# A change to a kernel

A Trainium2 kernel in raw Bass. Each change is traced through the code before it is run; then its result is given, and at the end why.

## The inputs

From the reference program:

~~~python
kernel_name = 'mk_seq_preln_d1_jaxref_r4_b359d8'
~~~

The reference program's inputs, by name, type and shape:

~~~text
L0_attn_x: float32 [16, 512, 256]
L0_attn_W_attn: float32 [256, 768]
L0_attn_b_attn: float32 [768]
L0_attn_W_proj: float32 [256, 256]
L0_attn_b_proj: float32 [256]
L0_ffn_ln_scale: float32 [256]
L0_ffn_ln_bias: float32 [256]
L0_ffn_gate_w: float32 [8, 256]
L0_ffn_Wg: float32 [8, 256, 512]
L0_ffn_Wu: float32 [8, 256, 512]
L0_ffn_Wd: float32 [8, 512, 256]
L0_ffn_sWg: float32 [256, 512]
L0_ffn_sWu: float32 [256, 512]
L0_ffn_sWd: float32 [512, 256]
~~~

## The kernel

This version passes the check below. Parts that the changes do not touch are left out, as marked.

~~~python
from contextlib import ExitStack
import numpy as np
import concourse.bass as bass
from concourse import mybir
F32 = mybir.dt.float32
F32R = mybir.dt.float32r
F16 = mybir.dt.float16
BF16 = mybir.dt.bfloat16
I32 = mybir.dt.int32
ALU = mybir.AluOpType
ACT = mybir.ActivationFunctionType
AX_X = mybir.AxisListType.X
RMAX = bass.bass_isa.ReduceOp.max
P = 128
# ... lines 15 to 20 left out
ROWS_AHEAD = 4
class Count:
    def __init__(self, sem):
        self.sem, self.base, self.n = sem, 0, 0
    def link(self, engine, instruction):
        instruction.then_inc(self.sem, 1)
        self.n += 1
        engine.wait_ge(self.sem, self.base + self.n)
def some(value):
    return not isinstance(value, int) or value > 0
def build(nc, x, w_attn, b_attn, w_proj, b_proj, ln_scale, ln_bias, gate_w, Wg, Wu, Wd, sWg, sWu, sWd, rope, out):
    NTOK, C = x.shape
# ... lines 33 to 42 left out
    KR = 48
    E = Wg.shape[0]
    HID = Wg.shape[2]
# ... lines 46 to 51 stand in the diff
    def scratch(name, shape, dt):
        return nc.dram_tensor(name, shape, dt, kind="Internal").ap()
    x1_d = scratch("x1_d", (NTOK, C), F32)
    xhl_d = scratch("xhl_d", (NTOK + P, 2 * C), F16)
    tok_d = scratch("tok_d", (P * BLOCKS, 2), I32)
    qk_d = scratch("qk_d", (2, 2, 4, P, T), F16)
# ... lines 58 to 60 left out
    with ExitStack() as ctx:
        def sb(name, shape, dt):
            return ctx.enter_context(nc.sbuf_tensor(name, shape, dt))
        ctx_a = ctx.enter_context(ExitStack())
        def sb_a(name, shape, dt):
            return ctx_a.enter_context(nc.sbuf_tensor(name, shape, dt))
        def sem(name):
            return ctx.enter_context(nc.semaphore(name))
        pair_s = ctx.enter_context(nc.psum_tensor("pair_s", [P, 2, 512], F32))
        pair_t = ctx.enter_context(nc.psum_tensor("pair_t", [P, 2, 512], F32))
        bank = [pair_s[:, 0], pair_s[:, 1], pair_t[:, 0], pair_t[:, 1]]
        bank += [ctx.enter_context(nc.psum_tensor(f"bank{i}", [P, 512], F32)) for i in range(4, 8)]
        ps_s, ps_t, ps_o, ps_q, ps_m, ps_y = bank[0:2], bank[2:4], bank[4], bank[5], bank[6], bank[7]
        ident_h = sb("ident_h", [P, P], F16)
# ... lines 75 to 86 left out
        silu_s = sb("silu_s", [P, 2], F32)
        h_s = sb("h_s", [P, 2], F32)
# ... lines 89 to 139 left out
        wbuf = sb("wbuf", [P, (E + 1) * SLOT], F16)
        wraw = wbuf[:].bitcast(F32).rearrange("p (s n) -> p s n", s=E + 1)
        xrow = sb("xrow", [P, ROWS_AHEAD, 2 * C], F16)
        xt = sb("xt", [P, 2, 2 * CC, P], F16)
        sg = sb("sg", [P, 2, HID], F32)
# ... lines 145 to 150 stand in the diff
        lrow = spare[:, 0:4 * 4 * 2 * C].rearrange("p (a t n) -> p a t n", a=4, t=4)
        xtl = spare[:, 4 * 4 * 2 * C:4 * 4 * 2 * C + 2 * 2 * 2 * CC * P].rearrange(
            "p (a t c n) -> p a t c n", a=2, t=2, c=2 * CC)
        zero_h = sb("zero_h", [P, 2 * C], F16)
# ... lines 155 to 158 left out
        lg = sb("lg", [P, TILES, E], F32)
        lg2 = sb("lg2", [P, TILES, E], F32)
        tmp = sb("tmp", [P, TILES, E], F32)
        oh = sb("oh", [P, 2, TILES, E], F32)
        sel = sb("sel", [P, TILES, E], BF16)
        m12 = sb("m12", [P, 4, TILES], F32)
# ... lines 165 to 174 stand in the diff
        dest_i = sb("dest_i", [P, TILES, 2], I32)
        tok_w = sb("tok_w", [P, TILES, 2, 2], I32)
# ... lines 177 to 193 stand in the diff
                 "s_in max_done m_in m_done mrow_in t_in exp_done sel_done pv_in o_done "
                 "ot_in y_done yT_in yT_done pr_in x1_done xb_done "
                 "var_done rstd_done varb_done rstdb_done xf_done hi_done lo_done "
                 "x1_out0 x1_out1 xhl_out0 xhl_out1 dve_link pool_link "
                 "shw_in shsplit_done misc_in bconst row_in0 row_in1 rowg0 rowg1 rowg2 rowg3 x1t_in0 x1t_in1 w_exp "
                 "xT_in xt_done g_in sg_done u_in h_done hT_in hh_done hl_done yp_in y_out "
# ... lines 200 to 204 left out
        S = {n: sem(n) for n in names}
# ... lines 206 to 225 left out
        PROJ, PROJ_B = ((3, 3), (1, 1)), ((3, 4), (1, 1))
# ... lines 227 to 235 left out
        def half_lag(j, *tables):
            lag, before = head_lag(PROJ_B, j), PROJ_B[j]
            for table in tables:
                lag += table[j] < before
                before = table[j]
            assert lag < 2
            return lag
        STEPS = (X1, X1_STATS, X1_VARIANCE, RSTD_B, ROWS, HIGH, LOW, ROWS_OUT)
# ... lines 244 to 246 left out
        def halves_here(at, table, b, prev, prev2):
            before = STEPS[:[table is t for t in STEPS].index(True) + 1]
            return [(j, b - 1 - half_lag(j, *before)) for j in range(2)
                    if table[j] == at and (prev2 if half_lag(j, *before) else prev)]
        def batches(engine, body, link=None, links=0):
# ... lines 252 to 255 left out
            before = link.n if link else 0
# ... lines 257 to 270 left out
        row_gathered = [S[f"rowg{k}"] for k in range(ROWS_AHEAD)]
# ... lines 272 to 281 left out
        N_SH = TILES
        N_ALL = TILES + BLOCKS
        def shared_blocks(engine, body, beside=None, first=None, second=None, middle=None, link=None, links=0):
# ... lines 285 to 293 left out
            before = link.n if link else 0
# ... lines 295 to 315 left out
            for k in range(4):
                n = TILES - 4 + k
                body(n, n % 2, n // 2, True, False)
# ... lines 319 to 332 stand in the diff
                                                   None, ALU.bitwise_and))
            link.link(dve, nc.vector.reciprocal(inv[:, r], top[:, r]))
            link.link(dve, nc.vector.tensor_scalar(wsc[:, r], inv[:, r], 2.0 ** 14, None, ALU.mult))
# ... lines 336 to 344 left out
        MATS = ((WG, CC * HID), (WU, CC * HID), (WD, HC * C))
        block = ctx.enter_context(nc.Block())
        @block.sync
        def _(sp):
# ... lines 349 to 379 left out
            sp.dma_start(wa[0:1, 2, :], b_attn.unsqueeze(0)).then_inc(S["w_in"], 16)
            sp.dma_start(cs[:], rope.unsqueeze(0).broadcast_to([P, 2, 256])).then_inc(S["w_in"], 16)
            load_x(0, 0)
            load_x(1, 1)
            sp.dma_start(bvb[:], b_attn[2 * C:].unsqueeze(0).broadcast_to([P, C])).then_inc(S["const_in"], 16)
            sp.dma_start(bpb[:], b_proj.unsqueeze(0).broadcast_to([P, C])).then_inc(S["const_in"], 16)
# ... lines 386 to 464 left out
            def body(n, par, half, prev, with_logits):
                if not isinstance(n, int) or n < TILES - 2:
                    rows(n + 2, par)
                if not isinstance(n, int) or n < TILES - 1:
                    residual_rows(n + 1, 1 - par)
                if prev:
                    sp.wait_ge(S["y_out"], n)
                    sp.sem_inc(S["sp_passed"], 1)
                    sp.dma_start(out[bass.ds((n - 1) * P, P), :], ysb[:, 1 - par]).then_inc(y_stored[1 - par], 16)
                if with_logits:
                    logit_rows(2 * n + 4, 2 * par)
                    logit_rows(2 * n + 5, 2 * par + 1)
# ... lines 477 to 515 left out
        def _(pool):
# ... lines 517 to 611 left out
            nc.gpsimd.iota(no_tok[:, :, 0], [[0, BLOCKS]], base=NTOK, channel_multiplier=1).then_inc(S["bconst"], 1)
            nc.gpsimd.memset(ones_b[:], 1.0)
            nc.gpsimd.memset(zeros[:], 0.0)
            nc.gpsimd.iota(iota_e[:], [[1, E]], base=0, channel_multiplier=0, allow_small_or_imprecise_dtypes=True)
            nc.gpsimd.iota(iota_j[:], [[P, TILES]], base=0, channel_multiplier=0,
                           allow_small_or_imprecise_dtypes=True)
            for k in range(2):
                nc.gpsimd.iota(tok_w[:, :, k, 0], [[P, TILES]], base=0, channel_multiplier=1)
# ... lines 620 to 628 stand in the diff
            nc.gpsimd.tensor_tensor(rvar[:, 1], rvar[:, 0], rhalf[:], ALU.pow).then_inc(S["route_rstd"], 1)
            pool.wait_ge(S["zero_st"], 16)
            pool.wait_ge(S["slots_done"], 1)
# ... lines 632 to 645 left out
            pool.wait_ge(S["blk_done"], 1)
            def gather(k):
                used = N_SH + k - ROWS_AHEAD + 1
                pool.wait_ge(S["xT_in"], max(used, N_SH))
                pool.sem_inc(S["pool_passed"], 1)
                pool.indirect_dma_start(
                    out=xrow[:, k % ROWS_AHEAD], out_offset=None, in_=xhl_d,
                    in_offset=bass.IndirectOffsetOnAxis(ap=tok_rows[:, k, 0:1], axis=0),
                ).then_inc(row_gathered[k % ROWS_AHEAD], 16)
            def add(k):
                if k > 1:
# ... lines 657 to 664 stand in the diff
                pool.wait_ge(S["y_out"], N_SH + k + 1)
                pool.sem_inc(S["pool_passed"], 1)
                pool.indirect_dma_start(
# ... lines 668 to 681 stand in the diff
        def _(act):
            def normalise(n, par, t):
                if t == 0:
# ... lines 685 to 687 left out
                last = nc.scalar.activation(xn[:, t], x_in[:, par, t], ACT.Identity, bias=shift[:, t:t + 1],
                                            scale=rstd[:, t:t + 1])
                if t == NT - 1:
                    last.then_inc(S["xn_done"], 1)
            def xn_high(n, c, src=ps_q):
# ... lines 693 to 695 left out
                nc.scalar.copy(xh[:, c, :], src[:]).then_inc(S["xh_done"], 1)
# ... lines 697 to 716 left out
            def exponentials(G, u, half):
# ... lines 718 to 720 left out
                nc.scalar.activation(prob[:, half, u].rearrange("p a n -> p (a n)"),
                                     pair_t[:].rearrange("p a n -> p (a n)"), ACT.Exp,
                                     scale=exp_by).then_inc(S["exp_done"], 1)
# ... lines 724 to 735 left out
            def body(b, par, cur, prev, prev2, nxt, nxt2):
                for g in range(NG):
# ... lines 738 to 740 left out
                    for s in range(UN):
# ... lines 742 to 750 left out
                        if s == O_OUT and has2:
# ... lines 752 to 756 left out
                            nc.scalar.copy(o_t[:, opar, (g - 2) % 4, :], ps_o[:]).then_inc(S["o_done"], 1)
# ... lines 758 to 777 left out
                        if not cur and prev and (g, s) in PREP_HIGH:
                            m = PREP_HIGH.index((g, s))
                            off, n = MATS[m]
                            act.wait_ge(S["top_in"], 1)
                            nc.scalar.activation(wsh[:, off:off + n], shared_raw[:, off // 2:off // 2 + n], ACT.Copy,
                                                 scale=wsc[:, 1, m:m + 1]).then_inc(S["shsplit_done"], 1)
            batches(act, body)
            def take_pair(r):
# ... lines 786 to 788 left out
                nc.scalar.copy(xtl[:, 1].rearrange("p t c n -> p (t c n)"), ps_lx[1]).then_inc(S["lxt_done1"], 1)
            def silu(n, par, r):
                act.wait_ge(S["g_in"], n + 1)
                if some(n - 1):
                    act.wait_ge(S["h_done"], n - 1)
                nc.scalar.activation(sg[:, par], ps_g[:], ACT.Silu, scale=silu_s[:, r:r + 1]
                                     ).then_inc(S["sg_done"], 1)
            def high(n):
                act.wait_ge(S["hT_in"], n + 1)
                if some(n):
                    act.wait_ge(S["yp_in"], n)
                nc.scalar.copy(hth[:].rearrange("p c n -> p (c n)"), ps_h[:]).then_inc(S["hh_done"], 1)
# ... lines 801 to 807 left out
            def second(e, k):
                off, n = MATS[k]
                act.wait_ge(S["wlo_done"], 3 * e + 1)
                nc.scalar.activation(wbuf[:, bass.ds(e * SLOT + off, n)],
                                     wraw[:, bass.ds(e + 1, 1), off // 2:off // 2 + n],
                                     ACT.Copy, scale=wsc[:, 0, k:k + 1]).then_inc(S["whi_done"], 1)
            def beside(n):
                if n == EXP_AT:
                    act.wait_ge(S["exp_in"], 1)
                    nc.scalar.activation(tmp[:], tmp[:], ACT.Exp)
                    nc.scalar.activation(m12[:, 3], m12[:, 2], ACT.Exp).then_inc(S["exp_out"], 1)
            shared_blocks(act, shared, beside, second=second)
            high(N_SH - 1)
# ... lines 821 to 841 stand in the diff
            def stats(n, par, j):
                if j == 0:
                    dve.wait_ge(x_loaded[par], 8 * n + 16 - 8 * par)
# ... lines 845 to 850 left out
            def variance(n):
# ... lines 852 to 856 left out
                nc.vector.tensor_scalar(mv[:, :, 1], mv[:, :, 1], EPS, None,
                                        ALU.add).then_inc(S["var_done"], 1)
            def input_shift(n):
                dve.wait_ge(S["rstd_done"], n + 1)
                nc.vector.scalar_tensor_tensor(out=shift[:], in0=mv[:, :, 0], scalar=-1.0, in1=rstd[:],
                                               op0=ALU.mult, op1=ALU.mult).then_inc(S["shift_done"], 1)
            def xn_low(n, c, src=ps_q):
                dve.wait_ge(S["xh_done"], 2 * n + c + 1)
                nc.vector.tensor_tensor(xl[:, c, :], src[:], xh[:, c, :].bitcast(F32),
                                        ALU.subtract).then_inc(S["xl_done"], 1)
            def qk_low(n, i, src=ps_q):
                dve.wait_ge(S["qkh_done"], 4 * n + i + 1)
                nc.vector.scalar_tensor_tensor(out=qkl[:, i, :], in0=src[:], scalar=bcol[:, i:i + 1],
                                               in1=qkh[:, i, :], op0=ALU.add,
                                               op1=ALU.subtract).then_inc(S["qkl_done"], 1)
# ... lines 872 to 881 left out
            def prologue():
# ... lines 883 to 922 left out
                nc.vector.tensor_tensor(wal[:], wa[:, 0:2, :], wah[:].bitcast(F32),
                                        ALU.subtract).then_inc(S["scales_done"], 1)
# ... lines 925 to 998 left out
            def low(bp, j):
                k = 2 * bp + j
                dve.wait_ge(S["hi_done"], k + 1)
                nc.vector.scalar_tensor_tensor(out=xhl[:, j, :, 1, :], in0=xf[:], scalar=X_SCALE,
                                               in1=xhl[:, j, :, 0, :], op0=ALU.mult,
                                               op1=ALU.subtract).then_inc(S["lo_done"], 1)
# ... lines 1005 to 1031 left out
            def prepare_low(m):
                off, n = MATS[m]
                dve.wait_ge(S["shsplit_done"], m + 1)
                nc.vector.scalar_tensor_tensor(out=wsh[:, off + n:off + 2 * n],
                                               in0=shared_raw[:, off // 2:off // 2 + n],
                                               scalar=wsc[:, 1, m:m + 1], in1=wsh[:, off:off + n],
                                               op0=ALU.mult, op1=ALU.subtract).then_inc(S["gprep"], 1)
# ... lines 1039 to 1089 left out
            def per_expert(v):
                return v.unsqueeze(1).broadcast_to([P, TILES, E])
            def step(instruction):
                link.link(dve, instruction)
# ... lines 1094 to 1112 left out
            def choose():
                V.tensor_tensor(sel[:], oh[:, 0], oh[:, 1], ALU.add).then_inc(S["sel_ready"], 1)
                step(V.tensor_tensor(tmp[:], lg[:], per_tile(m12[:, 0]), ALU.subtract))
                V.tensor_tensor(m12[:, 2], m12[:, 1], m12[:, 0], ALU.subtract).then_inc(S["exp_in"], 1)
# ... lines 1117 to 1127 left out
            def count():
                dve.wait_ge(S["ranks_in"], 1)
                totals = ps_r[1][:].rearrange("p (t e) -> p e t", e=E)
                for e in range(E):
                    last = V.tensor_tensor_scan(out=incl[:, e], data0=totals[:, e], data1=zeros[:], initial=0.0,
                                                op0=ALU.add, op1=ALU.add)
                step(last)
            def count_blocks():
# ... lines 1136 to 1150 stand in the diff
                    step(V.tensor_reduce(slot_f[:, k], lg2[:], AX_X, ALU.add))
                step(V.tensor_copy(slot_i[:], slot_f[:]))
                V.tensor_scalar(row_i[:, 0], slot_i[:], P - 1, None, ALU.bitwise_and)
                step(V.tensor_scalar(row_i[:, 1], slot_i[:], 7, None, ALU.logical_shift_right))
# ... lines 1155 to 1175 stand in the diff
            dve.wait_ge(S["bconst"], 2)
            step(V.tensor_scalar(rvar[:, 0], var_all[:], EPS, None, ALU.add))
            step(V.reciprocal(rvar[:, 1], rvar[:, 0]))
            step(V.tensor_tensor(rvar[:, 0], rvar[:, 1], var_all[:], ALU.mult))
            V.tensor_scalar(rvar[:, 0], rvar[:, 0], EPS, None, ALU.add).then_inc(S["route_var"], 1)
# ... lines 1181 to 1186 left out
            def take_rows(n, par):
                dve.wait_ge(S["xT_in"], n + 1)
                if some(n - 1):
                    dve.wait_ge(S["u_in"], n - 1)
                nc.vector.tensor_copy(xt[:, par].rearrange("p c n -> p (c n)"), ps_x16[:, 0:2 * C]
                                      ).then_inc(S["xt_done"], 1)
            def low(n):
                dve.wait_ge(S["hh_done"], n + 1)
                nc.vector.tensor_tensor(htl[:].rearrange("p c n -> p (c n)"), ps_h[:],
                                        hth[:].rearrange("p c n -> p (c n)"),
                                        ALU.subtract).then_inc(S["hl_done"], 1)
            def hidden(n, par, r):
                dve.wait_ge(S["u_in"], n + 1)
                dve.wait_ge(S["sg_done"], n + 1)
                if some(n):
                    dve.wait_ge(S["hT_in"], n)
                nc.vector.scalar_tensor_tensor(out=hb[:], in0=ps_u[:], scalar=h_s[:, r:r + 1], in1=sg[:, par],
                                               op0=ALU.mult, op1=ALU.mult).then_inc(S["h_done"], 1)
            def result(n, par, half):
                dve.wait_ge(S["yp_in"], n + 1)
                if some(16 * half):
                    dve.wait_ge(y_stored[par], 16 * half)
                dve.wait_ge(x1_loaded[par], 16 * half + 16)
                nc.vector.scalar_tensor_tensor(out=ysb[:, par], in0=ps_z[:, 0:C], scalar=y_s[:, 1:2],
                                               in1=x1t[:, par], op0=ALU.mult, op1=ALU.add
                                               ).then_inc(S["y_out"], 1)
# ... lines 1213 to 1224 left out
            def first(e, k):
                dve.wait_ge(S["w_exp"], 48 * e + 48)
                off, n = MATS[k]
# ... lines 1228 to 1233 left out
            def second(e, k):
                off, n = MATS[k]
                dve.wait_ge(S["whi_done"], 3 * e + k + 1)
                nc.vector.scalar_tensor_tensor(
                    out=wbuf[:, bass.ds(e * SLOT + (off + n), n)],
                    in0=wraw[:, bass.ds(e + 1, 1), off // 2:off // 2 + n].rearrange("p o n -> p (o n)"),
                    scalar=wsc[:, 0, k:k + 1], in1=wbuf[:, bass.ds(e * SLOT + off, n)],
                    op0=ALU.mult, op1=ALU.subtract).then_inc(S["wlo_done"], 1)
            take_rows(0, 0)
            def middle():
                dve.wait_ge(S["topped"], 2)
# ... lines 1245 to 1251 stand in the diff
            shared_blocks(dve, shared, beside, first, second, middle, link, 12)
            low(N_SH - 1)
            result(N_SH - 1, (N_SH - 1) % 2, (N_SH - 1) // 2)
# ... lines 1255 to 1269 stand in the diff
                pe.wait_ge(S["xn_done"], n + 1)
                if out is None:
                    out = ps_q
# ... lines 1273 to 1279 left out
            def products(out, pairs):
                n = 3 * len(pairs)
                i = 0
                for (lh, ll), (rh, rl) in pairs:
                    for a, m in ((lh, rh), (lh, rl), (ll, rh)):
                        last = nc.tensor.matmul(out, a, m, start=(i == 0), stop=(i == n - 1))
                        i += 1
                return last
            def project_qk(n, i, out=None):
# ... lines 1289 to 1294 left out
                col = 256 * (i % 2) + P * (i // 2)
# ... lines 1296 to 1310 left out
            def prologue():
# ... lines 1312 to 1315 left out
                for i in range(4):
                    col = 256 * (i % 2) + P * (i // 2)
# ... lines 1318 to 1484 left out
            def transpose_pair(n, par, p):
# ... lines 1486 to 1490 left out
                for t in range(2):
                    for c in range(2 * CC):
                        at = P * (2 * CC * t + c)
# ... lines 1494 to 1504 left out
            def weights(w, off, k, n, size):
                if w is None:
                    return wsh[:, off + k * n:off + (k + 1) * n], wsh[:, off + size + k * n:off + size + (k + 1) * n]
                return (wbuf[:, bass.ds(w + (off + k * n), n)], wbuf[:, bass.ds(w + (off + size + k * n), n)])
            def transpose_rows(n, slot, arrived, count):
                pe.wait_ge(arrived[slot], 16 * count + 16)
                if some(n):
                    pe.wait_ge(S["xt_done"], n)
                for c in range(2 * CC):
                    last = nc.tensor.transpose(ps_x16[:, P * c:P * (c + 1)], xrow[:, slot, P * c:P * (c + 1)],
                                               ident_h[:])
                last.then_inc(S["xT_in"], 1)
            def x_pair(par, c):
                return xt[:, par, c, :], xt[:, par, CC + c, :]
            def gate(n, par, w):
                pe.wait_ge(S["xt_done"], n + 1)
                if some(n):
                    pe.wait_ge(S["sg_done"], n)
                products(ps_g[:], [(x_pair(par, c), weights(w, WG, c, HID, CC * HID)) for c in range(CC)]
                         ).then_inc(S["g_in"], 1)
            def up(n, par, w):
                if some(n):
                    pe.wait_ge(S["h_done"], n)
                products(ps_u[:], [(x_pair(par, c), weights(w, WU, c, HID, CC * HID)) for c in range(CC)]
                         ).then_inc(S["u_in"], 1)
            def transpose_hidden(n):
                pe.wait_ge(S["h_done"], n + 1)
                if some(n):
                    pe.wait_ge(S["hl_done"], n)
                for k in range(HC):
                    last = nc.tensor.transpose(ps_h[:, P * k:P * (k + 1)], hb[:, P * k:P * (k + 1)], ident[:])
                last.then_inc(S["hT_in"], 1)
            def down(n, w):
                pe.wait_ge(S["hl_done"], n + 1)
                if some(n):
                    pe.wait_ge(S["y_out"], n)
                products(ps_z[:, 0:C], [((hth[:, k, :], htl[:, k, :]), weights(w, WD, k, C, HC * C))
                                        for k in range(HC)]).then_inc(S["yp_in"], 1)
# ... lines 1543 to 1576 left out
            transpose_hidden(N_SH - 1)
            down(N_SH - 1, None)
            pe.wait_ge(S["wlo_done"], 3 * E + 1)
            pe.wait_ge(S["blk_done"], 1)
            offset = [pe.alloc_register("offset_even"), pe.alloc_register("offset_odd")]
# ... lines 1582 to 1607 stand in the diff
    k = np.stack([np.cos(ang), np.sin(ang)]).astype(np.float32)
    return np.concatenate([k * np.float32(hd ** -0.5), k], axis=1)
INPUTS = ["L0_attn_x", "L0_attn_W_attn", "L0_attn_b_attn", "L0_attn_W_proj", "L0_attn_b_proj",
          "L0_ffn_ln_scale", "L0_ffn_ln_bias", "L0_ffn_gate_w", "L0_ffn_Wg", "L0_ffn_Wu", "L0_ffn_Wd",
          "L0_ffn_sWg", "L0_ffn_sWu", "L0_ffn_sWd"]
def kernel(**inputs):
# ... lines 1614 to 1619 left out
    gate = arrays["in_L0_ffn_gate_w"]
# ... lines 1621 to 1631 left out
~~~

## The check

Each version is built for the chip and then run in the instruction-level simulator with its race detector on. The run must end, and the outputs must be finite and agree with the reference within bounds. A version can fail by a data race, a semaphore race, a deadlock, NaN or inf, wrong values, a read of memory that it has not written, or a refusal by the build. The simulator fills memory that was never written with NaN and refuses most reads of bytes that still belong to an earlier tile. The race detector takes semaphore waits and drains, with what follows from them, as order. Queue order serves between TensorE's matmuls and transposes, except in the row-tile case below; on another engine it does not order a compute instruction's write after an earlier compute instruction's read, whatever the distance. It also counts as data races, when nothing orders them, two engines on one PSUM bank and 32-partition quadrant, reads included; two matmuls from different row tiles of one tiling mode into one bank and quadrant; and two Pool instructions in which different Q7 cores both read or both write the same 16 partitions, the cores being counted from each operand's start partition. A wait on an engine's compute instruction covers its earlier compute instructions. Most reads of SBUF or PSUM bytes last written under another tensor's name are refused, padding included.

## Change 1, to the kernel above

~~~diff
--- before.py
+++ after.py
@@ -46,6 +46,10 @@
     TILES = NTOK // P
     BLOCKS = (2 * NTOK + E * (P - 1)) // P
     BLOCKS += BLOCKS % 2
+    DBL = NTOK // P
+    SINGLE = BLOCKS - 2 * DBL
+    UNITS = DBL + SINGLE
+    assert SINGLE >= E and DBL % 2 == 0
     CC, HC = C // P, HID // P
     WG, WU, WD = 0, 2 * CC * HID, 4 * CC * HID
     SLOT = 4 * CC * HID + 2 * HC * C
@@ -145,6 +149,10 @@
         hb = sb("hb", [P, HID], F32)
         hth = sb("hth", [P, HC, P], F16)
         htl = sb("htl", [P, HC, P], F16)
+        xt2 = sb("xt2", [P, 2, 2 * CC, 2 * P], F16)
+        hb2 = sb("hb2", [P, 2, HID], F32)
+        hth2 = sb("hth2", [P, 2, HC, 2 * P], F16)
+        htl2 = sb("htl2", [P, 2, HC, 2 * P], F16)
         ysb = sb("ysb", [P, ROWS_AHEAD, C], F32)
         x1t = sb("x1t", [P, 2, C], F32)
         spare = wbuf[:, (E - 1) * SLOT:]
@@ -165,10 +173,12 @@
         rw = sb("rw", [P, 6, TILES], F32)
         iota_e = sb("iota_e", [P, E], F32)
         iota_j = sb("iota_j", [P, TILES], F32)
-        iota_b = sb("iota_b", [1, BLOCKS], F32)
+        iota_u = sb("iota_u", [1, UNITS], F32)
+        iota_s = sb("iota_s", [1, SINGLE], F32)
         incl = sb("incl", [P, E, TILES], F32)
         zeros = sb("zeros", [P, TILES], F32)
-        nblk = sb("nblk", [P, 4, E], F32)
+        nblk = sb("nblk", [P, 10, E], F32)
+        one_from = sb("one_from", [P, 1], F32)
         slot_f = sb("slot_f", [P, 2, TILES], F32)
         slot_i = sb("slot_i", [P, 2, TILES], I32)
         row_i = sb("row_i", [P, 3, 2, TILES], I32)
@@ -177,17 +187,22 @@
         tok_rows = sb("tok_rows", [P, BLOCKS, 2], I32)
         no_tok = sb("no_tok", [P, BLOCKS, 2], I32)
         row_w = sb("row_w", [P, BLOCKS], F32)
-        blk_cmp = sb("blk_cmp", [1, BLOCKS, E - 1], F32)
-        blk_f = sb("blk_f", [1, BLOCKS], F32)
-        blk_off = sb("blk_off", [1, BLOCKS], I32)
-        blk_new = sb("blk_new", [1, BLOCKS, E - 1], F32)
-        blk_first = sb("blk_first", [1, BLOCKS], F32)
-        blk_turn = sb("blk_turn", [1, BLOCKS], F32)
-        blk_wait = sb("blk_wait", [1, BLOCKS], I32)
+        unit_cmp = sb("unit_cmp", [1, UNITS, E - 1], F32)
+        unit_f = sb("unit_f", [1, UNITS], F32)
+        unit_off = sb("unit_off", [1, UNITS], I32)
+        one_cmp = sb("one_cmp", [1, SINGLE, E - 1], F32)
+        one_f = sb("one_f", [1, 3, SINGLE], F32)
+        spilt = sb("spilt", [1, 1], F32)
+        dbl_new = sb("dbl_new", [1, DBL, E - 1], F32)
+        dbl_first = sb("dbl_first", [1, DBL], F32)
+        blk_f = sb("blk_f", [1, DBL, 2], F32)
+        blk_turn = sb("blk_turn", [1, 2 * DBL], F32)
+        blk_wait = sb("blk_wait", [1, 2 * DBL], I32)
         ps_g, ps_u, ps_h, ps_x, ps_z, ps_l = bank[0], bank[1], bank[2], bank[3], bank[4], bank[5]
         ps_x16 = ps_x[:].bitcast(F16)
         ps_lx = [bank[k][:].bitcast(F16) for k in (6, 7)]
         ps_r = bank[6:8]
+        ps_gate, ps_up, ps_down = (bank[0], bank[2]), (bank[1], bank[5]), (bank[4], bank[6])
         names = ("k_filled const_in w_in x_in0 x_in1 res_in ops0 ops1 qks0 qks1 "
                  "pool_const attn_w qk_topped biascols scales_done "
                  "xn_done shift_done xnT_in xh_done xl_done qk_in qkh_done qkl_done v_in v_done "
@@ -319,14 +334,22 @@
                 if second:
                     for m in pieces[k]:
                         second(E - 2 + m // 3, m % 3)
-        def routed_blocks(engine, body):
-            for k in range(4):
-                body(N_SH + k, k, 0, k > 0, True)
-            with engine.Fori(1, BLOCKS // 4 - 1) as i:
-                for k in range(4):
-                    body(4 * i + (N_SH + k), k, i, True, True)
-            for k in range(4):
-                body(N_ALL - 4 + k, k, BLOCKS // 4 - 1, True, k < 3)
+        def unit_size(u):
+            return 0 if u < 0 or u >= UNITS else 2 if u < DBL else 1
+        def routed_units(engine, body):
+            for u in range(2):
+                body(u, 2 * u, 2 * u, 0, [unit_size(u + k) for k in (-2, -1, 0, 1)])
+            with engine.Fori(1, DBL // 2 - 1) as i:
+                for k in range(2):
+                    body(2 * i + k, 4 * i + 2 * k, 2 * k, i, [2, 2, 2, 2])
+            for u in range(DBL - 2, UNITS):
+                first = 2 * u if u < DBL else 2 * DBL + u - DBL
+                body(u, first, first % ROWS_AHEAD, first // ROWS_AHEAD, [unit_size(u + k) for k in (-2, -1, 0, 1)])
+        def slot_parity(u, slot):
+            return u % 2 if isinstance(u, int) else slot // 2
+        def slot_of(slot, turn, step):
+            at = slot + step
+            return at % ROWS_AHEAD, turn + at // ROWS_AHEAD
         def power_scale(dve, link, r):
             link.link(dve, nc.vector.tensor_scalar(top[:, r], top[:, r], 1e-9, None, ALU.max))
             link.link(dve, nc.vector.tensor_scalar(top[:, r].bitcast(I32), top[:, r].bitcast(I32), 0x7F800000,
@@ -620,9 +643,13 @@
             link.link(pool, nc.gpsimd.memset(before_b[:], 1.0))
             link.link(pool, nc.gpsimd.affine_select(out=before_b[:], in_=before_b[:], compare_op=ALU.is_gt,
                                                     fill=0.0, base=0, pattern=[[1, P]], channel_multiplier=-1))
-            nc.gpsimd.iota(blk_turn[:], [[16, BLOCKS // ROWS_AHEAD], [0, ROWS_AHEAD]], base=0, channel_multiplier=0,
+            nc.gpsimd.iota(blk_turn[:], [[16, 2 * DBL // ROWS_AHEAD], [0, ROWS_AHEAD]], base=0, channel_multiplier=0,
                            allow_small_or_imprecise_dtypes=True)
-            nc.gpsimd.iota(iota_b[:], [[1, BLOCKS]], base=0, channel_multiplier=0,
+            nc.gpsimd.iota(iota_s[:], [[1, SINGLE]], base=0, channel_multiplier=0,
+                           allow_small_or_imprecise_dtypes=True)
+            nc.gpsimd.iota(iota_u[:, DBL:], [[1, SINGLE // 2], [0, 2]], base=DBL, channel_multiplier=0,
+                           allow_small_or_imprecise_dtypes=True)
+            nc.gpsimd.iota(iota_u[:, 0:DBL], [[1, DBL]], base=0, channel_multiplier=0,
                            allow_small_or_imprecise_dtypes=True).then_inc(S["bconst"], 1)
             pool.wait_ge(S["bconst"], 2)
             pool.wait_ge(S["route_var"], 1)
@@ -657,8 +684,8 @@
                     pool.wait_ge(y_added[(k - 2) % ROWS_AHEAD], 16 * ((k - 2) // ROWS_AHEAD) + 16)
                     pool.sem_inc(S["pool_passed"], 1)
                 if k > 0:
-                    before = 16
-                    if k > ROWS_AHEAD:
+                    before = 16 * ((k - 1) // ROWS_AHEAD) + 16
+                    if ROWS_AHEAD < k < 2 * DBL:
                         before = pool.value_load(blk_wait[0:1, k - 1:k], min_val=16, max_val=16 * BLOCKS)
                     pool.wait_ge(y_added[(k - 1) % ROWS_AHEAD], before)
                     pool.sem_inc(S["pool_passed"], 1)
@@ -668,14 +695,16 @@
                     out=out, out_offset=bass.IndirectOffsetOnAxis(ap=tok_rows[:, k, 0:1], axis=0),
                     in_=ysb[:, k % ROWS_AHEAD], in_offset=None, compute_op=ALU.add
                 ).then_inc(y_added[k % ROWS_AHEAD], 16)
-            for k in range(ROWS_AHEAD - 1):
+            for k in range(ROWS_AHEAD):
                 gather(k)
             for par in range(2):
                 pool.wait_ge(y_stored[par], 16 * (TILES // 2))
-            for k in range(BLOCKS):
-                if k + ROWS_AHEAD - 1 < BLOCKS:
-                    gather(k + ROWS_AHEAD - 1)
-                add(k)
+            for k in range(0, BLOCKS, 2):
+                for t in range(k, k + 2):
+                    if t + ROWS_AHEAD < BLOCKS:
+                        gather(t + ROWS_AHEAD)
+                for t in range(k, k + 2):
+                    add(t)
             for k in range(ROWS_AHEAD):
                 pool.wait_ge(y_added[k], 16 * (BLOCKS // ROWS_AHEAD))
         @block.scalar
@@ -821,21 +850,33 @@
             act.wait_ge(S["row_w_done"], 1)
             for par in range(2):
                 act.wait_ge(y_stored[par], 16 * (TILES // 2))
-            def result(n, slot, turn):
-                act.wait_ge(S["yp_in"], n + 1)
+            def unit_silu(u, hh, w):
+                act.wait_ge(S["g_in"], 2 * u + (N_SH + hh + 1))
+                act.wait_ge(S["h_done"], 2 * u + (N_SH + hh - 1) if some(u) else N_SH)
+                nc.scalar.activation(sg[:, hh, 0:2 * w], ps_gate[hh][:, 0:2 * w], ACT.Silu, scale=silu_s[:, 0:1]
+                                     ).then_inc(S["sg_done"], 1)
+            def unit_high(u, par, hh, w, first_before):
+                act.wait_ge(S["h_done"], 2 * u + (N_SH + hh + 1))
+                if hh == 0 and some(first_before):
+                    act.wait_ge(S["yp_in"], first_before + N_SH)
+                nc.scalar.copy(hth2[:, par, 2 * hh:2 * hh + 2, 0:w],
+                               hb2[:, hh, 0:2 * w].rearrange("p (c n) -> p c n", c=2)).then_inc(S["hh_done"], 1)
+            def result(k, z, t, slot, turn):
+                act.wait_ge(S["yp_in"], k + (N_SH + 1))
                 if some(turn):
                     act.wait_ge(y_added[slot], 16 * turn)
-                nc.scalar.activation(ysb[:, slot], ps_z[:, 0:C], ACT.Copy, scale=row_w[:, bass.ds(n - N_SH, 1)]
-                                     ).then_inc(S["y_out"], 1)
-            def routed(n, slot, turn, prev, nxt):
-                if prev:
-                    high(n - 1)
-                silu(n, slot % 2, 0)
-                if prev:
-                    result(n - 1, (slot - 1) % ROWS_AHEAD, turn if slot else turn - 1)
-            routed_blocks(act, routed)
-            high(N_ALL - 1)
-            result(N_ALL - 1, (BLOCKS - 1) % ROWS_AHEAD, BLOCKS // ROWS_AHEAD - 1)
+                nc.scalar.activation(ysb[:, slot], ps_down[z][:, C * t:C * t + C], ACT.Copy,
+                                     scale=row_w[:, bass.ds(k, 1)]).then_inc(S["y_out"], 1)
+            def routed(u, first, slot, turn, sizes):
+                par, (_, before, n, _) = slot_parity(u, slot), sizes
+                for hh in range(2):
+                    unit_silu(u, hh, P * n)
+                    unit_high(u, par, hh, P * n, first - before)
+                for t in range(before):
+                    result(first - before + t, 1 - par, t, *slot_of(slot, turn, t - before))
+            routed_units(act, routed)
+            last = 2 * DBL + SINGLE - 1
+            result(last, (UNITS - 1) % 2, 0, last % ROWS_AHEAD, last // ROWS_AHEAD)
         @block.vector
         def _(dve):
             link = Count(S["dve_link"])
@@ -1136,15 +1177,31 @@
                 cmp = lg2[:].rearrange("p t e -> p (t e)").rearrange("p (e t) -> p e t", e=E)
                 step(V.tensor_tensor(cmp, incl[:, :, TILES - 1:TILES].broadcast_to([P, E, TILES]),
                                      iota_j[:].unsqueeze(1).broadcast_to([P, E, TILES]), ALU.is_gt))
-                step(V.tensor_reduce(nblk[:, 0], cmp, AX_X, ALU.add))
-                step(V.tensor_tensor_scan(out=nblk[:, 1], data0=nblk[:, 0], data1=zeros[:, 0:E], initial=0.0,
+                V.tensor_reduce(nblk[:, 0], cmp, AX_X, ALU.add)
+                step(V.tensor_reduce(nblk[:, 1], cmp.rearrange("p e (t a) -> p e t a", a=2)[:, :, :, 1], AX_X,
+                                     ALU.add))
+                step(V.scalar_tensor_tensor(out=nblk[:, 2], in0=nblk[:, 1], scalar=-2.0, in1=nblk[:, 0],
+                                            op0=ALU.mult, op1=ALU.add))
+                V.tensor_tensor_scan(out=nblk[:, 3], data0=nblk[:, 1], data1=zeros[:, 0:E], initial=0.0,
+                                     op0=ALU.add, op1=ALU.add)
+                step(V.tensor_tensor_scan(out=nblk[:, 5], data0=nblk[:, 2], data1=zeros[:, 0:E], initial=0.0,
                                           op0=ALU.add, op1=ALU.add))
-                step(V.tensor_tensor(nblk[:, 2], nblk[:, 1], nblk[:, 0], ALU.subtract))
-                step(V.tensor_scalar(nblk[:, 3], nblk[:, 2], float(P), None, ALU.mult))
+                V.tensor_tensor(nblk[:, 4], nblk[:, 3], nblk[:, 1], ALU.subtract)
+                V.tensor_scalar(one_from[:], nblk[:, 3, E - 1:E], 2.0 * P, 2.0 * P * DBL, ALU.mult, ALU.max)
+                V.tensor_scalar(nblk[:, 8], nblk[:, 1], 2.0 * P, None, ALU.mult)
+                step(V.tensor_tensor(nblk[:, 6], nblk[:, 5], nblk[:, 2], ALU.subtract))
+                V.tensor_scalar(nblk[:, 7], nblk[:, 4], 2.0 * P, None, ALU.mult)
+                step(V.scalar_tensor_tensor(out=nblk[:, 9], in0=nblk[:, 6], scalar=float(P),
+                                            in1=one_from[:].broadcast_to([P, E]), op0=ALU.mult, op1=ALU.add))
+                step(V.tensor_tensor(nblk[:, 9], nblk[:, 9], nblk[:, 8], ALU.subtract))
+                step(V.tensor_tensor(nblk[:, 9], nblk[:, 9], nblk[:, 7], ALU.subtract))
             def rows_in_order():
                 step(V.tensor_tensor(lg[:], inclt, ps_r[1][:].rearrange("p (t e) -> p t e", e=E), ALU.subtract))
                 step(V.tensor_tensor(lg[:], lg[:], ranks, ALU.add))
-                step(V.tensor_tensor(lg[:], lg[:], per_expert(nblk[:, 3]), ALU.add))
+                step(V.tensor_tensor(tmp[:], lg[:], per_expert(nblk[:, 8]), ALU.is_ge))
+                V.tensor_tensor(lg[:], lg[:], per_expert(nblk[:, 7]), ALU.add)
+                step(V.tensor_tensor(tmp[:], tmp[:], per_expert(nblk[:, 9]), ALU.mult))
+                step(V.tensor_tensor(lg[:], lg[:], tmp[:], ALU.add))
             def place():
                 for k in range(2):
                     step(V.tensor_tensor(lg2[:], oh[:, k], lg[:], ALU.mult))
@@ -1155,21 +1212,31 @@
                 V.scalar_tensor_tensor(out=dest_i[:].rearrange("p t k -> p k t"), in0=row_i[:, 0],
                                        scalar=float(BLOCKS), in1=row_i[:, 1],
                                        op0=ALU.mult, op1=ALU.add).then_inc(S["slots_done"], 1)
-            def experts_of_blocks():
-                step(V.tensor_tensor(blk_cmp[:], iota_b[:].unsqueeze(2).broadcast_to([1, BLOCKS, E - 1]),
-                                     nblk[0:1, 1, 0:E - 1].unsqueeze(1).broadcast_to([1, BLOCKS, E - 1]),
-                                     ALU.is_ge))
-                step(V.tensor_reduce(blk_f[:], blk_cmp[:], AX_X, ALU.add))
-                step(V.tensor_scalar(blk_off[:], blk_f[:], float(SLOT), None, ALU.mult))
-                step(V.tensor_scalar(blk_f[:], iota_b[:], 1.0, None, ALU.add))
-                step(V.tensor_tensor(blk_new[:], blk_f[:].unsqueeze(2).broadcast_to([1, BLOCKS, E - 1]),
-                                     nblk[0:1, 1, 0:E - 1].unsqueeze(1).broadcast_to([1, BLOCKS, E - 1]),
-                                     ALU.is_equal))
-                step(V.tensor_scalar(blk_f[:], blk_f[:], nblk[0:1, 1, E - 1:E], None, ALU.is_ge))
-                step(V.tensor_reduce(blk_first[:], blk_new[:], AX_X, ALU.max))
-                step(V.tensor_tensor(blk_f[:], blk_f[:], blk_first[:], ALU.max))
-                V.scalar_tensor_tensor(out=blk_wait[:], in0=blk_f[:], scalar=16.0, in1=blk_turn[:],
-                                       op0=ALU.mult, op1=ALU.add).then_inc(S["blk_done"], 1)
+            def experts_of_units():
+                ends = nblk[0:1, 3, 0:E - 1].unsqueeze(1)
+                all_dbl = nblk[0:1, 3, E - 1:E]
+                V.tensor_tensor(dbl_new[:], iota_u[:, 0:DBL].unsqueeze(2).broadcast_to([1, DBL, E - 1]),
+                                ends.broadcast_to([1, DBL, E - 1]), ALU.is_equal)
+                V.tensor_scalar(spilt[:], all_dbl, 2.0, -2.0 * DBL, ALU.mult, ALU.add)
+                step(V.tensor_tensor(unit_cmp[:], iota_u[:].unsqueeze(2).broadcast_to([1, UNITS, E - 1]),
+                                     ends.broadcast_to([1, UNITS, E - 1]), ALU.is_ge))
+                V.tensor_reduce(dbl_first[:], dbl_new[:], AX_X, ALU.max)
+                V.tensor_scalar(spilt[:], spilt[:], 0.0, None, ALU.max)
+                step(V.tensor_reduce(unit_f[:], unit_cmp[:], AX_X, ALU.add))
+                V.tensor_scalar(blk_f[:, :, 1], iota_u[:, 0:DBL], all_dbl, None, ALU.is_ge)
+                step(V.tensor_scalar(one_f[:, 0], iota_s[:], spilt[:], None, ALU.subtract))
+                V.tensor_tensor(blk_f[:, :, 0], blk_f[:, :, 1], dbl_first[:], ALU.max)
+                V.tensor_scalar(one_f[:, 1], one_f[:, 0], 0.0, None, ALU.is_lt)
+                step(V.tensor_tensor(one_cmp[:], one_f[:, 0].unsqueeze(2).broadcast_to([1, SINGLE, E - 1]),
+                                     nblk[0:1, 5, 0:E - 1].unsqueeze(1).broadcast_to([1, SINGLE, E - 1]), ALU.is_ge))
+                V.tensor_tensor(unit_f[:, DBL:], unit_f[:, DBL:], one_f[:, 1], ALU.mult)
+                step(V.tensor_reduce(one_f[:, 2], one_cmp[:], AX_X, ALU.add))
+                step(V.tensor_tensor(unit_f[:, DBL:], unit_f[:, DBL:], one_f[:, 2], ALU.add))
+                V.tensor_scalar(unit_off[:], unit_f[:], float(SLOT), None, ALU.mult)
+                flags = blk_f[:].rearrange("o d k -> o (d k)")
+                V.scalar_tensor_tensor(out=blk_wait[:, 0:2 * DBL - 1], in0=flags[:, 1:], scalar=16.0,
+                                       in1=blk_turn[:, 0:2 * DBL - 1], op0=ALU.mult, op1=ALU.add
+                                       ).then_inc(S["blk_done"], 1)
             dve.wait_ge(S["lo_done"], 2 * NB)
             for stored in (*x1_stored, *xhl_stored):
                 dve.wait_ge(stored, 16 * NB)
@@ -1245,7 +1312,7 @@
                 scale_columns(dve, link, 0)
             AFTER = {8: route_logits, 9: lambda: largest(0, lg), 10: lambda: one_hot(0),
                      11: lambda: largest(1, lg2), 12: lambda: one_hot(1), 13: choose, 15: weigh, 16: count,
-                     17: count_blocks, 18: rows_in_order, 19: place, 20: experts_of_blocks}
+                     17: count_blocks, 18: rows_in_order, 19: place, 20: experts_of_units}
             def beside(n):
                 if n in AFTER:
                     AFTER[n]()
@@ -1255,15 +1322,35 @@
             dve.wait_ge(S["rows_in"], 16)
             nc.vector.tensor_scalar(row_w[:], tok_rows[:, :, 1].bitcast(F32), y_s[:, 0:1], None, ALU.mult
                                     ).then_inc(S["row_w_done"], 1)
-            def routed(n, slot, turn, prev, nxt):
-                if prev:
-                    low(n - 1)
-                hidden(n, slot % 2, 0)
-                if nxt:
-                    take_rows(n + 1, 1 - slot % 2)
-            take_rows(N_SH, 0)
-            routed_blocks(dve, routed)
-            low(N_ALL - 1)
+            def unit_rows(u, par, end, w):
+                dve.wait_ge(S["xT_in"], end + N_SH)
+                dve.wait_ge(S["u_in"], 2 * u + (N_SH - 2) if some(u) else N_SH)
+                nc.vector.tensor_copy(xt2[:, par, :, 0:w],
+                                      ps_x16[:, 0:2 * CC * w].rearrange("p (c n) -> p c n", c=2 * CC)
+                                      ).then_inc(S["xt_done"], 1)
+            def unit_hidden(u, hh, w):
+                dve.wait_ge(S["u_in"], 2 * u + (N_SH + hh + 1))
+                dve.wait_ge(S["sg_done"], 2 * u + (N_SH + hh + 1))
+                if some(u):
+                    dve.wait_ge(S["hh_done"], 2 * u + (N_SH + hh - 1))
+                nc.vector.scalar_tensor_tensor(out=hb2[:, hh, 0:2 * w], in0=ps_up[hh][:, 0:2 * w], scalar=h_s[:, 0:1],
+                                               in1=sg[:, hh, 0:2 * w], op0=ALU.mult, op1=ALU.mult
+                                               ).then_inc(S["h_done"], 1)
+            def unit_low(u, par, hh, w):
+                dve.wait_ge(S["hh_done"], 2 * u + (N_SH + hh + 1))
+                nc.vector.tensor_tensor(htl2[:, par, 2 * hh:2 * hh + 2, 0:w],
+                                        hb2[:, hh, 0:2 * w].rearrange("p (c n) -> p c n", c=2),
+                                        hth2[:, par, 2 * hh:2 * hh + 2, 0:w], ALU.subtract).then_inc(S["hl_done"], 1)
+            def routed(u, first, slot, turn, sizes):
+                par, (_, _, n, after) = slot_parity(u, slot), sizes
+                unit_hidden(u, 0, P * n)
+                unit_low(u, par, 0, P * n)
+                unit_hidden(u, 1, P * n)
+                if after:
+                    unit_rows(u + 1, 1 - par, first + (n + after), P * after)
+                unit_low(u, par, 1, P * n)
+            unit_rows(0, 0, 2, 2 * P)
+            routed_units(dve, routed)
         @block.tensor
         def _(pe):
             def transpose_xn(n, c, out=None):
@@ -1582,26 +1669,59 @@
             offset_down = pe.alloc_register("offset_down")
             def at(register):
                 return pe.snap(register, min_val=0, max_val=(E - 1) * SLOT)
-            def routed(n, slot, turn, prev, nxt):
-                par = slot % 2
-                if prev:
-                    transpose_hidden(n - 1)
+            def unit_rows(u, first, n, slot, turn):
+                for t in range(n):
+                    here, count = slot_of(slot, turn, t)
+                    pe.wait_ge(row_gathered[here], 16 * count + 16)
+                    if t == 0:
+                        pe.wait_ge(S["xt_done"], u + N_SH)
+                    for c in range(2 * CC):
+                        to = P * (n * c + t)
+                        last = nc.tensor.transpose(ps_x16[:, to:to + P], xrow[:, here, P * c:P * (c + 1)], ident_h[:])
+                    last.then_inc(S["xT_in"], 1)
+            def hidden_half(out, par, hh, w, begin, off):
+                for k in range(2):
+                    col = P * (2 * hh + k)
+                    i = 0
+                    for c in range(CC):
+                        high, low = (bass.ds(begin + (off + part * CC * HID + c * HID + col), P) for part in range(2))
+                        for a, x in ((high, c), (high, CC + c), (low, c)):
+                            last = nc.tensor.matmul(out[:, w * k:w * k + w], wbuf[:, a], xt2[:, par, x, 0:w],
+                                                    start=(i == 0), stop=(i == 3 * CC - 1))
+                            i += 1
+                return last
+            def unit_hidden(u, par, hh, w, begin):
+                if hh == 0:
+                    pe.wait_ge(S["xt_done"], u + (N_SH + 1))
+                pe.wait_ge(S["sg_done"], 2 * u + (N_SH + hh - 1) if some(u) else N_SH)
+                if hh == 1 and not some(u):
+                    pe.wait_ge(S["hl_done"], N_SH)
+                hidden_half(ps_gate[hh], par, hh, w, begin, WG).then_inc(S["g_in"], 1)
+                pe.wait_ge(S["h_done"], 2 * u + (N_SH + hh - 1) if some(u) else N_SH)
+                hidden_half(ps_up[hh], par, hh, w, begin, WU).then_inc(S["u_in"], 1)
+            def unit_down(u, par, n, free, begin):
+                pe.wait_ge(S["hl_done"], 2 * u + (N_SH + 2))
+                pe.wait_ge(S["y_out"], free + N_SH)
+                for t in range(n):
+                    products(ps_down[par][:, C * t:C * t + C],
+                             [((hth2[:, par, k, P * t:P * (t + 1)], htl2[:, par, k, P * t:P * (t + 1)]),
+                               weights(begin, WD, k, C, HC * C)) for k in range(HC)]).then_inc(S["yp_in"], 1)
+            def routed(u, first, slot, turn, sizes):
+                par, (before2, before, n, after) = slot_parity(u, slot), sizes
                 begin = at(offset[par])
-                gate(n, par, begin)
-                up(n, par, begin)
-                if prev:
+                for hh in range(2):
+                    unit_hidden(u, par, hh, P * n, begin)
+                if before:
                     pe.reg_mov(offset_down, offset[1 - par])
-                if nxt:
-                    pe.reg_load(offset[1 - par], blk_off[0:1, bass.ds(n - (N_SH - 1), 1)])
-                    transpose_rows(n + 1, (slot + 1) % ROWS_AHEAD, row_gathered,
-                                   turn if slot < ROWS_AHEAD - 1 else turn + 1)
-                if prev:
-                    down(n - 1, at(offset_down))
-            pe.reg_load(offset[0], blk_off[0:1, 0:1])
-            transpose_rows(N_SH, 0, row_gathered, 0)
-            routed_blocks(pe, routed)
-            transpose_hidden(N_ALL - 1)
-            down(N_ALL - 1, at(offset[(N_ALL - 1) % 2]))
+                if after:
+                    pe.reg_load(offset[1 - par], unit_off[0:1, bass.ds(u + 1, 1)])
+                    unit_rows(u + 1, first + n, after, *slot_of(slot, turn, n))
+                if before:
+                    unit_down(u - 1, 1 - par, before, first - (before + before2), at(offset_down))
+            pe.reg_load(offset[0], unit_off[0:1, 0:1])
+            unit_rows(0, 0, 2, 0, 0)
+            routed_units(pe, routed)
+            unit_down(UNITS - 1, (UNITS - 1) % 2, 1, BLOCKS - 2, at(offset[(UNITS - 1) % 2]))
 def rope_table(heads, hd):
     theta = (1.0 / 10000.0 ** (np.arange(0, hd, 2, dtype=np.float32) / np.float32(hd))).astype(np.float32)
     ang = (np.arange(heads, dtype=np.float32)[:, None] * theta[None, :]).reshape(-1)
~~~

### Trace

**Step 1, the hunks in order.**
- Constants: DBL, SINGLE, UNITS, with an assert.
- SBUF: adds xt2, hb2, hth2, htl2 (4096 B each per partition for C=256, HID=512).
- Routing scratch: iota_b becomes iota_u/iota_s, nblk grows to 10 rows, and one_from is added. The blk_* buffers become unit_*, one_*, dbl_*, spilt and a blk_wait of 2·DBL.
- PSUM names: ps_gate = banks 0, 2; ps_up = banks 1, 5; ps_down = banks 4, 6.
- routed_blocks becomes routed_units, with unit_size, slot_parity and slot_of.
- Pool: new iotas, a changed `before` in add, gathers in pairs four ahead.
- ACT: unit_silu, unit_high, result per block (sg_done, hh_done, y_out).
- DVE: count_blocks, rows_in_order, experts_of_units, then unit_rows, unit_hidden, unit_low.
- PE: unit_rows, hidden_half, unit_hidden, unit_down (xT_in, g_in, u_in, yp_in).

**Step 2, constants and space.** hth2 is indexed `2 * hh:2 * hh + 2`, so HC=4 and HID=512. ps_x16 holds 1024 f16 columns, and 2·CC·256 = 1024 gives CC=2, C=256. For E=8, E·127//128 = 7, BLOCKS = 2·TILES+8 and SINGLE = 8, so the assert holds when TILES is even. The four new buffers xt2, hb2, hth2 and htl2 take about 16 KiB per partition; the total cannot be formed because many allocations are left out.

**Step 3, unit trips.** u=0: blocks 0,1, slot 0, turn 0. u=1: blocks 2,3, slot 2. In the loop at i=1, k=0: u=2, first=4, slot 0, turn 1. For u=DBL: first=2·DBL, one block. `slot_of(0, i, -2)` gives slot 2, turn i-1, which is block 4i-2. The numbering agrees.

**Step 4, pool.** Do the gathers deadlock against the adds? Iteration 2j gathers unit j+2, then adds unit j. PE transposes unit u+1 before down(u-1), and that gather follows only the adds of unit u-2, whose down ran in routed(u-1). In the tail, block 2·DBL+4 is needed at u=DBL+3, and its gather follows the adds of 2·DBL-2 and 2·DBL-1, already produced at u=DBL. Progress holds.

gather(k) waits `xT_in` at N_SH+k-3, which is block k-4 transposed; unit_rows increments per block. That frees the xrow slot.

**Step 5, add.** blk_wait[k-1] holds flags[k]·16 + 16·((k-1)//4). flags for an odd k inside a double are 0 while u < all_dbl, so the two blocks share one expert, whose tokens do not repeat. A unit that starts an expert equals some end, so dbl_first is 1. Index k-1 ≤ 2·DBL-2 is written. At k=4 and k≥2·DBL the previous add is always awaited. No overlap on tokens remains.

**Step 6, routing arithmetic.** nblk1 counts the odd j, so it is floor(blocks/2). A rank below 256·nblk1 goes to rank + 256·nblk4. The rest add nblk9, giving rank + one_from + 128·nblk6 − 256·nblk1. Doubles beyond DBL fall into pairs of singles, matched by iota_u's `[[1, SINGLE // 2], [0, 2]]` and spilt. Each dependent pair has a `step` between; an unstepped instruction such as nblk7 is covered by the wait on the later one. In rows_in_order the `lg` add follows the stepped read into tmp. Values and order hold.

**Step 7, DVE reuse of hb2.** unit_low(u-1,1) reads hb2[1]; does anything order unit_hidden(u,1)'s write after it? unit_high(u,0) waits h_done for unit_hidden(u,0), which is later on DVE than that low; unit_low(u,0) then waits its hh_done before unit_hidden(u,1). For hh=0, the xt_done of unit_rows(u) follows low(u-1,0), and u_in carries it back. Both ordered.

**Step 8, xt2, hth2, htl2.** xt2[par] is rewritten after u_in = N_SH+2u-2, all of unit u-2. hth2[par] waits `yp_in` at first_before + N_SH, which counts every block through unit u-2. htl2 inherits that through hh_done. Closed.

**Step 9, banks at the handover.** Bank 2 as gate 1 waits `hl_done` N_SH, the last read of ps_h. Banks 0 and 1 wait sg_done and h_done at N_SH. Banks 5 and 6 were last read before blk_done on the printed route. Bank 4 waits y_out N_SH. Bank 3 waits `xt_done` u+N_SH, and DVE's copy waits xT_in for both blocks of the unit (`end`), so no transpose runs beside it. Gate and up raise one increment per half, after both k groups.

**Step 10, ps_down inside a double.** unit_down runs `for t in range(n):` with `products(ps_down[par][:, C * t:C * t + C], ...).then_inc(S["yp_in"], 1)` inside the loop. With C=256 fp32, t=0 uses bytes 0–1023 and t=1 uses bytes 1024–2047 of the same 2 KiB bank.

ACT's `result(k, z, t, ...)` waits `yp_in` at k + (N_SH + 1). For unit 0, block 0, that is N_SH+1, raised when the t=0 group ends. ACT then copies `ps_down[z][:, C * t:C * t + C]` out of bank 4.

Meanwhile PE goes straight to the twelve t=1 matmuls into bank 4. Its waits, `hl_done` and `y_out` at free + N_SH, stand before the loop; nothing in the loop waits for ACT's read.

Does another line hold ACT back? Before the read, `result` has only `yp_in` and, when turn > 0, `y_added[slot]`, which belongs to an older block. Neither follows t=1. All 128 partitions are in both accesses. The Trainium skill's PSUM page says that a TensorE write and a ScalarE read in one bank and quadrant collide even at disjoint columns. This is unordered for every double unit, first in routed(1).

**Step 11, the counts after that.** `free` = first − (before + before2) is the first block of unit u-2, so the bank is guarded against unit u-3. The last call with BLOCKS−2 agrees. The values themselves stay right, since t=1's start clears only bits of a finished group.

**Step 12, weighing.** Routing, slots and handovers close; the SBUF total stays open. The one definite fault is the per-block `yp_in` over a bank shared by both blocks: ACT's read of block 0 and PE's writes of block 1 have no order. The forecast is a data race in PSUM bank 4 (then bank 6).

Verdict before the run: it fails with a data race (chance of passing: 6 in 100).

### Result

The version failed with a data race.

~~~text
PsumBankConflict: PSUM bank conflict (core 0): Activation READ(bank4) and the earlier PE WRITE(bank4) both use PSUM bank 4, partitions 0-31, and nothing orders them: the earlier instruction is PE instruction #8858 and engine Activation is only synchronized with PE instructions through #8846.
Prior Instruction I-17675 :  PE Matmult out=[dt.float32@bank4_set+256:[[512, 128], [1, 256]]] in=[dt.float16@wbuf_set:R[PE_tmp_17653][[55296, 128], [1, 256]], dt.float16@htl2_set+896:[[2048, 128], [1, 128]]] start_tensor_calc=False stop_tensor_calc=True tile_size=(128, 128) tile_position=(0, 0)  update:S[yp_in]++1
Current Instruction I-7579 : ACT Activation wait:S[yp_in]>=65 out=[dt.float32@ysb_set:[[1024, 128], [1, 256]]] in=[dt.float32@bank4_set:[[512, 128], [1, 256]], 0, dt.float32@row_w_set:[[136, 128], [1, 1]], 0] func=ActivationFunctionType.Copy  update:S[y_out]++1
~~~

## Trying a fix

Step 10 found it. ACT's wait `yp_in>=65` is k=0 with N_SH=64, covering PE only through #8846; #8858 is the twelfth t=1 matmul, at bank4_set+256. In this fix each read follows its whole unit. Waiting for the unit's end in `result` keeps the per-block counts used elsewhere.

~~~diff
--- before.py
+++ after.py
@@ -862,6 +862,6 @@
                 nc.scalar.copy(hth2[:, par, 2 * hh:2 * hh + 2, 0:w],
                                hb2[:, hh, 0:2 * w].rearrange("p (c n) -> p c n", c=2)).then_inc(S["hh_done"], 1)
-            def result(k, z, t, slot, turn):
-                act.wait_ge(S["yp_in"], k + (N_SH + 1))
+            def result(k, end, z, t, slot, turn):
+                act.wait_ge(S["yp_in"], end + N_SH)
                 if some(turn):
                     act.wait_ge(y_added[slot], 16 * turn)
@@ -874,8 +874,8 @@
                     unit_high(u, par, hh, P * n, first - before)
                 for t in range(before):
-                    result(first - before + t, 1 - par, t, *slot_of(slot, turn, t - before))
+                    result(first - before + t, first, 1 - par, t, *slot_of(slot, turn, t - before))
             routed_units(act, routed)
             last = 2 * DBL + SINGLE - 1
-            result(last, (UNITS - 1) % 2, 0, last % ROWS_AHEAD, last // ROWS_AHEAD)
+            result(last, last + 1, (UNITS - 1) % 2, 0, last % ROWS_AHEAD, last // ROWS_AHEAD)
         @block.vector
         def _(dve):
~~~

In `routed`, `first` is the end of the previous unit, so both reads wait for its last product; the final call waits for BLOCKS + N_SH. No count changes. PE's t=1 products wait for nothing from this unit's `result`, so no cycle arises. The next writer of the bank already waits on `y_out`. No SBUF is added. The remaining risk is a later fault that the first one hid, in the tail or in left-out lines. Chance of passing: 86 in 100.

The patched version passed the check.

The run confirms that waiting for the unit's end orders both reads of a double unit after its last product. It was not run on a chip. The patch cures the fault. It gives up the overlap of block 0's read with block 1's products, which one shared bank cannot allow. For a single unit the count is as before. No second place to mend shows in the printed lines.

## Why change 1 failed

The rule comes from the message and the PSUM page of the Trainium skill: two engines on one bank and quadrant need an order, even at disjoint columns.

Before the change each block had `ps_z` to itself: `down` waited for the previous block's `y_out`, so one `yp_in` per block was enough.

A chip would be harmed if the accesses overlap: that page reports `PSUM_COLLISION`, status 1004 and wrong data for colliding reads. Not run on a chip.

The trace in hindsight. Step 10 decided it and holds: it set the per-block `yp_in` against the shared bank and named the first case, in `routed(1)`.

Step 11's guard also recounts correctly: `first - (before + before2)` covers unit u-3, the bank's previous user, and the patched version leaves it alone. Its remark that the values stay right holds for the accumulation alone: on a chip a read of block 0 that collides with block 1's writes can return wrong data.

Step 9's claim on banks 5 and 6 leans on left-out readers, and step 2 left the space total open. The patched version keeps the new buffers, routing and `add` waits, which settles those doubts for this check.

To carry over. When a change packs two blocks' matmul groups into one PSUM bank but still signals each block, check whether the reader released by the first signal can meet the second group's writes in that bank and quadrant, disjoint columns included. If banks or counts are then reassigned, recount the wait that frees each bank.
